# A change to a kernel

A Trainium2 kernel in raw Bass. Each change is traced through the code before it is run; then its result is given, and at the end why.

## The inputs

From the reference program:

~~~python
kernel_name = 'mk_xattn_ffn_d2_seqx_r2_41bdc3'
~~~

The reference program's inputs, by name, type and shape:

~~~text
x: float32 [8, 512, 512]
ctx_1024: float32 [8, 512, 512]
L0_xattn_Wq: float32 [512, 512]
L0_xattn_bq: float32 [512]
L0_xattn_Wk: float32 [512, 512]
L0_xattn_bk: float32 [512]
L0_xattn_Wv: float32 [512, 512]
L0_xattn_bv: float32 [512]
L0_xattn_Wo: float32 [512, 512]
L0_xattn_bo: float32 [512]
L0_ffn_Wc: float32 [512, 32, 4]
L0_ffn_bc: float32 [32, 4]
L0_ffn_W1: float32 [32, 4, 512, 32]
L0_ffn_b1: float32 [32, 4, 32]
L0_ffn_W2: float32 [32, 4, 512, 32]
L0_ffn_b2: float32 [32, 4, 512]
L1_xattn_igate_kernel: float32 [1536, 8]
L1_xattn_igate_bias: float32 [8]
L1_xattn_fgate_kernel: float32 [1536, 8]
L1_xattn_fgate_bias: float32 [8]
L1_ffn_W1: float32 [2048, 512]
L1_ffn_b1: float32 [2048]
L1_ffn_W2: float32 [512, 2048]
L1_ffn_b2: float32 [512]
~~~

## The kernel

This version passes the check below. Parts that the changes do not touch are left out, as marked.

~~~python
import numpy as np
import concourse.bass as bass
from concourse import mybir
from contextlib import ExitStack
F32 = mybir.dt.float32
BF16 = mybir.dt.bfloat16
F32R = mybir.dt.float32r
I32 = mybir.dt.int32
I16 = mybir.dt.int16
ALU = mybir.AluOpType
ACT = mybir.ActivationFunctionType
AX = mybir.AxisListType
P = 128
B, S, D = 8, 512, 512
T = S // P
C = D // P
LN_EPS = 1e-5
H0, DH0 = 16, 32
EXP, SETS, F = 32, 4, 32
# ... lines 20 to 48 left out
class Banks:
    def __init__(self, ctx, sems, nc, name, n, jobs, before=0):
        self.n = n
        self.before = [len(range(k, before, n)) for k in range(n)]
        self.per = [len(range(k, jobs, n)) for k in range(n)]
        self.t = [ctx.enter_context(nc.psum_tensor(f"{name}{k}", [P, 512], F32)) for k in range(n)]
        self.full = [sems.make(f"{name}_full{k}") for k in range(n)]
        self.free = [sems.make(f"{name}_free{k}") for k in range(n)]
    def bank(self, j):
        return self.t[j % self.n]
    def base(self, b, j):
        return 0 if b is None else b * self.per[j % self.n] + self.before[j % self.n]
    def wait_free(self, eng, b, j):
        eng.wait_ge(self.free[j % self.n], self.base(b, j) + (j // self.n + 1))
    def wait_full(self, eng, b, j):
        eng.wait_ge(self.full[j % self.n], self.base(b, j) + (j // self.n + 1))
    def wait_read(self, eng, b, j):
        eng.wait_ge(self.free[j % self.n], self.base(b, j) + (j // self.n + 2))
    def give_ahead(self, eng):
        for k in range(self.n):
            eng.sem_inc(self.free[k], 1)
class Chain:
    def __init__(self, eng, sem, b, per, before=0):
        self.eng, self.sem, self.b, self.per, self.before, self.n = eng, sem, b, per, before, 0
    def step(self, ins, apart=False):
        self.n += 1
        ins.then_inc(self.sem, 1)
        self.eng.wait_ge(self.sem, self.b * self.per + (self.before + self.n))
        if apart:
            self.n += 1
            self.eng.sem_inc(self.sem, 1)
    def close(self):
        assert self.n == self.per, (self.n, self.per)
def make_identity(nc, pool, sem, ident):
    nc.gpsimd.memset(ident[:, :], 0.0).then_inc(sem, 1)
# ... lines 84 to 86 left out
class Ring(Banks):
    def wait_free(self, eng, base, j):
        eng.wait_ge(self.free[j % self.n], base + (j // self.n + 1))
    def wait_full(self, eng, base, j):
        eng.wait_ge(self.full[j % self.n], base + (j // self.n + 1))
    def wait_read(self, eng, base, j):
        eng.wait_ge(self.free[j % self.n], base + (j // self.n + 2))
ROOT_STEPS = 12
def inverse_root(nc, step, dst, src, eps, value, square, parts=range(4)):
# ... lines 96 to 103 left out
class Norm:
    def __init__(self, ctx, sems, nc, name):
        self.nc = nc
        sb = lambda n, shape: ctx.enter_context(nc.sbuf_tensor(f"{name}_{n}", shape, F32))
        self.stats, self.mv, self.rstd = sb("stats", [P, T, 6]), sb("mv", [P, T, 2]), sb("rstd", [P, T])
        self.value, self.square = sb("value", [P, T]), sb("square", [P, T])
    def tile_stats(self, src, t):
        return self.nc.vector.bn_stats(self.stats[:, t, :], src[:, t, :])
    def moments(self, dve, chain, last):
        chain.step(last, apart=True)
        for t in range(T):
            last = self.nc.vector.bn_aggr(self.mv[:, t, :], self.stats[:, t, :])
        chain.step(last, apart=True)
    def scale(self, chain, parts=range(4)):
        inverse_root(self.nc, chain.step, self.rstd[:, :], self.mv[:, :, 1], LN_EPS, self.value[:, :], self.square[:, :], parts)
    def tile_result(self, src, dst, t):
        return self.nc.vector.tensor_scalar(dst[:, t, :], src[:, t, :], self.mv[:, t, 0:1], self.rstd[:, t:t + 1],
                                            ALU.subtract, ALU.mult)
    def on_vector(self, dve, chain, src, dst):
        for t in range(T):
            last = self.tile_stats(src, t)
        self.moments(dve, chain, last)
        self.scale(chain)
        for t in range(T):
            last = self.tile_result(src, dst, t)
        return last
def attention_phase(nc, sems, A, scratch, pool_stack_in):
    ctx = ExitStack()
    sb = lambda name, shape, dt=F32: ctx.enter_context(nc.sbuf_tensor("a_" + name, shape, dt))
    sem = lambda name: sems.make("a_" + name)
    tiled = lambda d: d.rearrange("b (t p) d -> b p t d", p=P)
    UNITS = H0 * T
    ALL = B * UNITS
    HM = P // DH0
    GROUPS = H0 // HM
    SCALE = DH0 ** -0.5
# ... lines 140 to 145 stand in the diff
    tile_of = lambda U: U % UG // HM
    head_of = lambda U: U % UNITS // UG * HM + U % HM
    PRODUCTS = ((0, 1, "Q", 1, 0), (4, 1, "K", 2, 0), (8, 1, "Q", 2, 0), (12, 1, "O", 0, -1), (16, 1, "O", 1, -1),
# ... lines 149 to 160 stand in the diff
    STEPS = ALL + PERM_AT + 2
    jobs = {k: n for n, k in enumerate(FIRST_PRODUCTS)}
    entries = {k: n for n, k in enumerate(FIRST_TURNS)}
    product_at = {g: [] for g in range(STEPS)}
    product_ended = {g: [] for g in range(-1, STEPS)}
    turn_at = {g: [] for g in range(STEPS)}
    for g in range(STEPS):
        if 1 <= g <= ALL:
            entries["P", g - 1] = len(entries)
        b, u = divmod(g, UNITS)
        for first, per, kind, n, off in PRODUCTS:
# ... lines 172 to 177 left out
        for at, kind, n, off in TURNS:
# ... lines 179 to 182 left out
    with ctx:
        w = {k: sb(k, [P, C, D]) for k in ("Wq", "Wk", "Wv", "Wo")}
        wc = sb("wc", [P, C, ES])
        biases = sb("biases", [P, 3, C])
        bq, bk, bv = (biases[:, k, :] for k in range(3))
        bo = sb("bo", [P, D])
        bc = sb("bc", [P, 1])
        tie, tie_i = sb("tie", [P, TG]), sb("tie_i", [P, TG])
# ... lines 191 to 203 stand in the diff
        rsumT = sb("rsumT", [P, S])
        attnT = sb("attnT", [P, 2, C, S])
        logit = sb("logit", [P, GB, TG])
        gmax = sb("gmax", [P, GB])
# ... lines 208 to 211 left out
        wscale, rscale = sb("wscale", [P, 2]), sb("rscale", [P, 2])
        norm0, norm1 = Norm(ctx, sems, nc, "a_norm0"), Norm(ctx, sems, nc, "a_norm1")
        work = Ring(ctx, sems, nc, "a_work", 2, 2)
        score = Ring(ctx, sems, nc, "a_score", 3, 3)
        turn = Ring(ctx, sems, nc, "a_turn", 2, 2)
        mix = Ring(ctx, sems, nc, "a_mix", 1, 1)
        loaded = sem("loaded")
        w_in = {k: sem(k + "_in") for k in w}
        x_in, x1_in, xs_read = sem("x_in"), sem("x1_in"), sem("xs_read")
        c_in = [sem(f"c_in{k}") for k in range(2)]
# ... lines 222 to 228 stand in the diff
        wide_ready = sem("wide_ready")
        x1_ready, x1_stored = sem("x1_ready"), sem("x1_stored")
        xn1_ready, xn1_stored = sem("xn1_ready"), sem("xn1_stored")
        permT_ready, permT_stored = sem("permT_ready"), sem("permT_stored")
        perm_stored = sem("perm_stored")
        dve_chain, pool_const = sem("dve_chain"), sem("pool_const")
        tie_ready, wq_ready, bo_ready, bo_full = (sem(n) for n in ("tie_ready", "wq_ready", "bo_ready", "bo_full"))
        bias_in, w_first = sem("bias_in"), {k: sem(k + "_first") for k in ("Wq", "Wk")}
        sp_parted, pe_parted, act_parted = sem("sp_parted"), sem("pe_parted"), sem("act_parted")
# ... lines 238 to 241 left out
        def stack_parts(eng, kind, M):
            b, m = divmod(M, GROUPS)
            if M >= 2:
                score.wait_full(eng, 0, (M - 1) * UG - 1)
            work.wait_read(eng, 0, jobs[kind, b, m])
            for i, part in enumerate({"K": KEY_PARTS, "Q": QUERY_PARTS}[kind]):
                for g in range(HM):
                    eng.dma_start(stack[kind][i * DH0:(i + 1) * DH0, M % 2, g, :].bitcast(F32),
                                  parts[kind][g * DH0:(g + 1) * DH0, part, :].bitcast(F32)).then_inc(stack_in[kind][M % 2], 16)
# ... lines 251 to 257 stand in the diff
                sp.dma_start(cT[:, 0], A["ctx_T"][0]).then_inc(c_in[0], 16)
                sp.dma_start(w["Wk"][:, :, 0:P], A["L0_xattn_Wk"].rearrange("(c p) n -> p c n", p=P)[:, :, 0:P]).then_inc(w_first["Wk"], 16)
                sp.dma_start(w["Wv"][:, :, :], A["L0_xattn_Wv"].rearrange("(c p) n -> p c n", p=P)).then_inc(w_in["Wv"], 16)
                sp.dma_start(w["Wk"][:, :, P:D], A["L0_xattn_Wk"].rearrange("(c p) n -> p c n", p=P)[:, :, P:D]).then_inc(w_in["Wk"], 16)
                sp.dma_start(w["Wo"][:, :, :], A["L0_xattn_Wo"].rearrange("(c p) n -> p c n", p=P)).then_inc(w_in["Wo"], 16)
                sp.dma_start(cT[:, 1], A["ctx_T"][1]).then_inc(c_in[1], 16)
                stack_parts(sp, "K", 0)
                stack_parts(sp, "K", 1)
                for b in range(B):
# ... lines 267 to 270 left out
                    if b > 0:
                        sp.wait_ge(x1_ready, b)
                        sp.dma_start(tiled(scratch["x1"])[b - 1], x1[:, :, :]).then_inc(x1_stored, 16)
                        sp.wait_ge(xn1_ready, b)
                        sp.dma_start(tiled(scratch["xn1"])[b - 1], xn1[:, :, :]).then_inc(xn1_stored, 16)
                    if b + 1 < B:
                        stack_parts(sp, "K", (b + 1) * GROUPS)
                    if b > 0:
                        sp.wait_ge(permT_ready, b)
                        sp.dma_start(scratch["permT"][b - 1], logit[:, :, :].rearrange("p g t -> p (g t)")).then_inc(permT_stored, 16)
                sp.wait_ge(x1_ready, B)
                sp.dma_start(tiled(scratch["x1"])[B - 1], x1[:, :, :]).then_inc(x1_stored, 16)
                sp.wait_ge(xn1_ready, B)
                sp.dma_start(tiled(scratch["xn1"])[B - 1], xn1[:, :, :]).then_inc(xn1_stored, 16)
                sp.wait_ge(permT_ready, B)
                sp.dma_start(scratch["permT"][B - 1], logit[:, :, :].rearrange("p g t -> p (g t)")).then_inc(permT_stored, 16)
                for stored in (x1_stored, xn1_stored, permT_stored, perm_stored):
                    sp.wait_ge(stored, 16 * B)
# ... lines 289 to 291 left out
            def _(pool):
                for ring in (work, score, turn, mix):
                    ring.give_ahead(pool)
                make_identity(nc, pool, pool_const, ident)
                nc.gpsimd.iota(tie_i[:, :], [[1, TG]], base=0, channel_multiplier=0,
                               allow_small_or_imprecise_dtypes=True).then_inc(tie_ready, 1)
                for tile, fill in ((one, 1.0), (up, ROUND), (down, -ROUND)):
                    nc.gpsimd.memset(tile[:, :], fill).then_inc(pool_const, 1)
                stack_parts(pool, "Q", 0)
# ... lines 301 to 306 stand in the diff
                        last = nc.gpsimd.tensor_tensor(x1[:, t, :], x1[:, t, :], bo[:, :], ALU.add)
                    last.then_inc(res_ready, 1)
                    if b + 1 < B:
                        stack_parts(pool, "Q", (b + 1) * GROUPS)
            @block.scalar
            def _(act):
                act.dma_start(xs[:, :, :], tiled(A["x"])[0]).then_inc(x_in, 16)
# ... lines 314 to 319 stand in the diff
                def turned(kind, b, n):
# ... lines 321 to 326 stand in the diff
                        dst = rsumT[:, :]
                    elif kind == "PM":
# ... lines 329 to 338 stand in the diff
                        return
                    j = jobs[kind, b, n]
                    work.wait_full(act, 0, j)
                    src = work.bank(j)[:, :]
                    if kind == "V":
                        nc.scalar.copy(v[:, b % 2, n, :], src).then_inc(work.free[j % 2], 1)
                    else:
                        if b or n:
                            wait_stack(act, kind, b * GROUPS + n - 1)
                        nc.scalar.activation(parts[kind][:, 0, :], src, ACT.Identity,
                                             bias={"K": bk, "Q": bq}[kind][:, n:n + 1]).then_inc(hi_ready, 1)
                def exponentials(U):
                    act.wait_ge(max_ready, U + 1)
                    if U >= 4:
                        turn.wait_full(act, 0, entries["P", U - 4])
# ... lines 354 to 359 stand in the diff
                    elif w > PIECES:
                        act.wait_ge(w_rounded, 4 * (w - PIECES))
                    act.dma_start(weights[:, :, :].rearrange("p k n -> p (k n)"), A["ffn_W"][w % PIECES]).then_inc(weights_in, 16)
# ... lines 363 to 367 left out
                def scale_weights(w, k):
# ... lines 369 to 372 left out
                    nc.scalar.activation(weights[:, k, :], weights[:, k, :], ACT.Identity, bias=up[:, :],
                                         scale=rscale[:, h:h + 1]).then_inc(w_scaled, 1)
# ... lines 375 to 380 left out
                def store_weights(w, k):
                    n = w - PIECES
                    act.wait_ge(w_rounded, 4 * n + k + 1)
                    act.dma_start(scratch["W"][n, :, k * 512:(k + 1) * 512], rounded[:, :]).then_inc(w_stored, 16)
                act.wait_ge(pool_const, 5)
                act.wait_ge(bias_in, 16)
                nc.scalar.mul(bq[:, :], bq[:, :], SCALE).then_inc(wq_ready, 1)
                act.wait_ge(w_first["Wq"], 16)
                nc.scalar.mul(w["Wq"][:, :, 0:P], w["Wq"][:, :, 0:P], SCALE).then_inc(wq_ready, 1)
                act.wait_ge(wq_ready, 2)
# ... lines 391 to 403 stand in the diff
                for g in range(STEPS):
                    b, u = divmod(g, UNITS)
                    if g < ALL:
                        exponentials(g)
                    if 1 <= g <= ALL and g % 2 == 1:
                        probs_out(nc.scalar.copy, act, g - 1)
# ... lines 410 to 413 left out
                    for job in product_ended[g - 1]:
                        product_out(*job)
                    piece, r = divmod(g, PIECE_UNITS)
                    k, rest = divmod(r - PIECE_AT, PIECE_STEP)
                    if piece < 2 * PIECES and 0 <= k < 4:
                        if rest == 0:
                            (sum_weights if piece < PIECES else scale_weights)(piece, k)
                        if rest == 2 and piece >= PIECES:
# ... lines 422 to 427 stand in the diff
                        if piece + 1 < 2 * PIECES:
                            load_weights(piece + 1)
                    if u == 26 and b + 2 < B:
                        act.wait_ge(xs_read, b + 2)
                        act.dma_start(xs[:, :, :], tiled(A["x"])[b + 2]).then_inc(x_in, 16)
                        work.wait_full(act, 0, jobs["K", b, GROUPS - 1])
                        act.dma_start(cT[:, b % 2], A["ctx_T"][b + 2]).then_inc(c_in[b % 2], 16)
                    if u == 44 and b < B:
# ... lines 436 to 438 left out
                        act.sem_inc(act_parted, 1)
                        act.dma_start(x1[:, :, :], tiled(A["x"])[b]).then_inc(x1_in, 16)
                    if u == PERM_AT and b >= 1:
                        turn.wait_read(act, 0, entries["PM", b - 1, 0])
                        act.dma_start(scratch["perm"].rearrange("(b t) p e -> b p t e", t=T)[b - 1], perm[:, :, :]).then_inc(perm_stored, 16)
            @block.vector
            def _(dve):
                dve.wait_ge(tie_ready, 1)
                nc.vector.tensor_scalar(tie[:, :], tie_i[:, :], 1e-6 / (TG - 1), None, ALU.mult).then_inc(tie_ready, 1)
                dve.wait_ge(tie_ready, 2)
                chain = Chain(dve, dve_chain, 0, 0)
                def low(kind, b, n):
                    j = jobs[kind, b, n]
# ... lines 452 to 457 stand in the diff
                                            negate=True).then_inc(max_ready, 1)
                def widen(M):
                    heads = slice(M % GROUPS * HM, M % GROUPS * HM + HM)
                    score.wait_read(dve, 0, M * UG + UG - 1)
                    chain.step(nc.vector.reciprocal(rsum[:, :, :], sums[:, heads, :]))
                    if M > 0:
                        turn.wait_full(dve, 0, entries["R", (M - 1) // GROUPS, (M - 1) % GROUPS])
                    nc.vector.tensor_copy(rwide[:, :, :, :], rsum[:, :, :].rearrange("p h t -> p t h").unsqueeze(3)
                                          .to_broadcast([P, T, HM, DH0])).then_inc(wide_ready, 1)
                def scale_mixed(M):
                    b, m = divmod(M, GROUPS)
                    turn.wait_read(dve, 0, entries["R", b, m])
                    mix.wait_full(dve, 0, M)
                    nc.vector.tensor_tensor(attnT[:, b % 2, m, :], mix.bank(M)[:, :], rsumT[:, :], ALU.mult).then_inc(mix.free[0], 1)
                def add_residual(b, t):
                    j = jobs["O", b, t]
                    if t == 0:
                        dve.wait_ge(res_ready, b + 1)
                    work.wait_full(dve, 0, j)
                    nc.vector.tensor_tensor(x1[:, t, :], work.bank(j)[:, :], x1[:, t, :], ALU.add).then_inc(work.free[j % 2], 1)
                    work.wait_read(dve, 0, j)
                    return norm1.tile_stats(x1, t)
                def choose(b):
# ... lines 481 to 484 left out
                    nc.vector.scalar_tensor_tensor(
                        logit[:, :, :], work.bank(j)[:, :].rearrange("p (g t) -> p g t", g=GB), bc[:, 0:1],
                        tie[:, :].unsqueeze(1).to_broadcast([P, GB, TG]), ALU.add, ALU.add).then_inc(work.free[j % 2], 1)
# ... lines 488 to 495 left out
                def weight_scales():
                    j = entries["SUM", SUM_BATCH, 0]
                    turn.wait_full(dve, 0, j)
                    nc.vector.tensor_scalar(wscale[:, :], turn.bank(j)[:, 0:2], 1.0 / (HID * D), 1e-5, ALU.mult, ALU.max).then_inc(turn.free[j % 2], 1)
                    turn.wait_read(dve, 0, j)
                    dve.sem_inc(rscale_ready, 1)
                    nc.vector.reciprocal(rscale[:, :], wscale[:, :]).then_inc(rscale_ready, 1)
                def clip_weights(w, k):
# ... lines 504 to 513 stand in the diff
                    b, u = divmod(g, UNITS)
                    if g + 1 < ALL:
                        maximum(g + 1)
                    if 1 <= g <= ALL and g % 2 == 0:
                        probs_out(nc.vector.tensor_copy, dve, g - 1)
                    if g > 0:
                        for job in product_ended[g - 2]:
                            if job[0] in ("K", "Q"):
# ... lines 522 to 529 left out
                    for job in product_ended[g - 1]:
                        if job[0] == "O":
                            last = add_residual(*job[1:])
                            if job[2] == T - 1:
                                norm1.moments(dve, chain, last)
                                dve.sem_inc(x1_ready, 1)
                    if b + 1 < B:
                        if u == STATS_AT:
                            dve.wait_ge(x_in, (b + 1) * 16 + 16)
                        if STATS_AT <= u < STATS_AT + T:
# ... lines 540 to 553 stand in the diff
                        if u == 39:
                            if b >= 2:
                                dve.wait_ge(xn1_stored, (b - 1) * 16)
                        if u in (40, 41):
                            for t in (2 * (u - 40), 2 * (u - 40) + 1):
                                last = norm1.tile_result(x1, xn1, t)
                        if u == 41:
                            chain.step(last)
# ... lines 562 to 565 left out
                    k, rest = divmod(r - PIECE_AT, PIECE_STEP)
# ... lines 567 to 573 left out
            def _(pe):
                pe.wait_ge(pool_const, 5)
                def scores(U):
                    M, t, g = group_of(U), tile_of(U), U % HM
                    if U % UG == 0:
                        wait_stack(pe, "K", M)
                        pe.sem_inc(pe_parted, 1)
                        wait_stack(pe, "Q", M)
                    score.wait_free(pe, 0, U)
                    nc.tensor.matmul(score.bank(U)[:, :], stack["Q"][:, M % 2, g, t * P:(t + 1) * P], stack["K"][:, M % 2, g, :],
                                     start=True, stop=True).then_inc(score.full[U % 3], 1)
                def turn_probs(U):
                    j = entries["P", U]
                    score.wait_read(pe, 0, U)
                    turn.wait_free(pe, 0, j)
                    for k in range(T):
                        last = nc.tensor.transpose(turn.bank(j)[:, k * P:(k + 1) * P], prob[:, U % 4, k * P:(k + 1) * P], ident[:, :])
                    last.then_inc(turn.full[j % 2], 1)
                def mix_values(q):
                    M, t = q // T, q % T
                    b = M // GROUPS
                    if t == 0:
                        mix.wait_free(pe, 0, M)
                        if M == 0:
                            pe.wait_ge(bo_ready, 1)
                            pe.sem_inc(pe_parted, 1)
                        if M % GROUPS == 0:
                            work.wait_read(pe, 0, jobs["V", b, T - 1])
                        pe.sem_inc(pe_parted, 1)
                    for U in (q * HM + HM - 2, q * HM + HM - 1):
                        turn.wait_read(pe, 0, entries["P", U])
                    cols = slice(t * P, (t + 1) * P)
                    for k in range(T):
# ... lines 607 to 613 stand in the diff
                    j = entries[kind, b, n]
                    cols = slice(n * P, (n + 1) * P)
                    if kind == "SUM":
                        turn.wait_free(pe, 0, j)
                        pe.wait_ge(w_total, 1)
# ... lines 619 to 633 stand in the diff
                    for t in range(T):
                        last = nc.tensor.transpose(turn.bank(j)[:, t * P:(t + 1) * P], src_of(t), ident[:, :])
                    last.then_inc(turn.full[j % 2], 1)
                def product(kind, b, n, steps):
# ... lines 638 to 647 stand in the diff
                            pe.sem_inc(pe_parted, 1)
                        if kind == "O" and n == 0:
                            mix.wait_read(pe, 0, b * GROUPS + GROUPS - 1)
                        work.wait_free(pe, 0, j)
                    lhsT_of, rhs_of = {"K": (lambda c: w["Wk"][:, c, cols], lambda c: cT[:, b % 2, c, :]),
                                       "Q": (lambda c: w["Wq"][:, c, cols], lambda c: xT[:, c, :]),
                                       "V": (lambda c: cT[:, b % 2, c, cols], lambda c: w["Wv"][:, c, :]),
                                       "O": (lambda c: attnT[:, b % 2, c, cols], lambda c: w["Wo"][:, c, :]),
                                       "L": (lambda c: wc[:, c, :], lambda c: attnT[:, b % 2, c, :])}[kind]
                    for c in steps:
                        last = nc.tensor.matmul(work.bank(j)[:, :], lhsT_of(c), rhs_of(c), start=c == 0, stop=c == C - 1)
                    if C - 1 in steps:
                        last.then_inc(work.full[j % 2], 1)
                pe.wait_ge(w_first["Wk"], 16)
                product("K", 0, 0, range(C))
# ... lines 663 to 676 stand in the diff
                for g in range(STEPS):
                    if g + AHEAD < ALL:
                        scores(g + AHEAD)
# ... lines 680 to 686 stand in the diff
                    for job in turn_at[g]:
                        turn_tiles(*job)
                    if g == 1:
                        pe.wait_ge(w_in["Wo"], 16)
                        pe.wait_ge(loaded, 16 * N_LOADS)
                        pe.wait_ge(bias_in, 16)
                        pe.sem_inc(pe_parted, 1)
# ... lines 694 to 697 left out
def experts_phase(nc, sems, A, scratch):
    ctx = ExitStack()
    sb = lambda name, shape, dt=F32: ctx.enter_context(nc.sbuf_tensor("b_" + name, shape, dt))
    sem = lambda name: sems.make("b_" + name)
# ... lines 702 to 704 left out
    CW = CH * P
    NE = 4
    GROUPS = EXP // NE
# ... lines 708 to 713 left out
    with ctx:
# ... lines 715 to 717 left out
        xn = sb("xn", [P, 2, T, CW])
# ... lines 719 to 726 left out
        work = Ring(ctx, sems, nc, "b_work", 6, 6)
# ... lines 728 to 737 left out
        sp_parted, pe_parted, act_parted = (sem(n) for n in ("sp_parted", "pe_parted", "act_parted"))
        with nc.Block() as block:
            @block.sync
            def _(sp):
                res_d = scratch["res"].rearrange("g (e s) d -> e g s d", s=SETS)
                perm_d = scratch["perm"].rearrange("(b t) p e -> b p t e", t=T)
                def load_rows(h, b):
# ... lines 745 to 749 left out
                    sp.dma_start(xn[:, m % 2], tiled(scratch["xn1"])[b, :, :, h * CW:(h + 1) * CW]).then_inc(xn_in[m % 2], 16)
# ... lines 751 to 939 left out
def tail_phase(nc, sems, A, scratch, out):
    ctx = ExitStack()
    sb = lambda name, shape, dt=F32: ctx.enter_context(nc.sbuf_tensor("c_" + name, shape, dt))
    sem = lambda name: sems.make("c_" + name)
# ... lines 944 to 949 left out
    FG = 32
# ... lines 951 to 1051 left out
    def items(order):
        first, period, rest = order
        for kind, n, m in first:
# ... lines 1055 to 1059 left out
        for kind, n, off in rest:
            yield kind, B + off, n
    job, count = {}, {"work": 0, "mix": 0, "ff": 0}
    for kind, m, n in items(PE_ORDER):
# ... lines 1064 to 1066 left out
    with ctx:
        ident, identb = sb("ident", [P, P]), sb("identb", [P, P], BF16)
# ... lines 1069 to 1075 left out
        wscale = sb("wscale", [P, 2])
# ... lines 1077 to 1080 left out
        xn = sb("xn", [P, T, D])
        xT, cT = sb("xT", [P, C, S]), sb("cT", [P, C, S])
# ... lines 1083 to 1098 left out
        mv, rstd = [sb(f"mv{k}", [P, T, 2]) for k in range(2)], [sb(f"rstd{k}", [P, T]) for k in range(2)]
# ... lines 1100 to 1108 left out
        work = Ring(ctx, sems, nc, "c_work", 3, 3)
# ... lines 1110 to 1118 left out
        xn_ready, xT_ready = sem("xn_ready"), sem("xT_ready")
# ... lines 1120 to 1135 left out
        dve_chain, act_chain, pool_chain = sem("dve_chain"), sem("act_chain"), sem("pool_chain")
        identb_ready, gkv_ready = sem("identb_ready"), sem("gkv_ready")
        pe_parted, pool_parted, sp_parted, dve_parted, act_parted = (
            sem(n) for n in ("pe_parted", "pool_parted", "sp_parted", "dve_parted", "act_parted"))
# ... lines 1140 to 1142 left out
        cols = lambda t: slice(t * P, (t + 1) * P)
# ... lines 1144 to 1146 left out
        def wait_full(eng, kind, m, n, k=0):
            ring = {"work": work, "mix": mix, "ff": ff}[BANKS_OF[kind][0]]
            ring.wait_full(eng, 0, job[kind, m, n] + k)
        def wait_read(eng, kind, m, n, k=0):
            ring = {"work": work, "mix": mix, "ff": ff}[BANKS_OF[kind][0]]
            ring.wait_read(eng, 0, job[kind, m, n] + k)
        with nc.Block() as block:
# ... lines 1154 to 1240 left out
            def _(pool):
# ... lines 1242 to 1247 left out
                chain = Chain(pool, pool_chain, 0, 0)
# ... lines 1249 to 1312 left out
            def _(act):
# ... lines 1314 to 1322 left out
                chain = Chain(act, act_chain, 0, 0)
# ... lines 1324 to 1348 left out
                def normalize(k, m):
# ... lines 1350 to 1356 left out
                    for t in range(T):
                        nc.scalar.activation(xn[:, t, :], x[:, m % NX, t, :], ACT.Identity, bias=nmr[k][:, t:t + 1],
                                             scale=rstd[k][:, t:t + 1]).then_inc((xn_ready, xh_ready)[k], 1)
                def round_tokens(m):
                    act.wait_ge(xr_ready, m + 1)
                    for t in range(T):
                        nc.scalar.activation(xn[:, t, :], xn[:, t, :], ACT.Identity, bias=rndo[:, :],
                                             scale=xr[:, t:t + 1]).then_inc(xround_ready, 1)
# ... lines 1365 to 1377 left out
                def logs(m):
                    if m > 0:
                        wait_full(act, "ROWS", m - 1, 0)
                    row = gate_rows[:, 0, :]
# ... lines 1382 to 1405 left out
                def round_hidden(f, t):
                    act.wait_ge(hscale_ready, f * T + t + 1)
                    nc.scalar.activation(hidden(f, t), hidden(f, t), ACT.Identity, bias=rndo[:, :],
                                         scale=hr[:, t:t + 1]).then_inc(hround_ready, 1)
# ... lines 1410 to 1449 left out
            def _(dve):
# ... lines 1451 to 1455 left out
                chain = Chain(dve, dve_chain, 0, 0)
# ... lines 1457 to 1461 left out
                def tile_stats(k, m, t):
                    return nc.vector.bn_stats(stats[k][:, t, :], x[:, m % NX, t, :])
                def moments(k, m):
                    if m > 0:
                        dve.wait_ge((xn_ready, xh_ready)[k], m * T)
                    for t in range(T):
                        last = nc.vector.bn_aggr(mv[k][:, t, :], stats[k][:, t, :])
                    step(last)
                    seed(k, m, mv[k][:, :, 1], LN_EPS, value[k][:, :], rstd[k][:, :])
# ... lines 1471 to 1481 left out
                def rows(m):
                    row = lambda k: gate_rows[:, k, :]
# ... lines 1484 to 1509 left out
                def columns(m):
# ... lines 1511 to 1517 left out
                    turned = work.bank(j)[:, 0:3 * P].rearrange("p (a t h) -> p a t h", a=3, h=FG)
# ... lines 1519 to 1651 left out
            def _(pe):
# ... lines 1653 to 1663 left out
                def scatter(m, t):
# ... lines 1665 to 1677 left out
                    for part in (b2h, b2l):
                        last = nc.tensor.matmul(bank[:, :], permT[:, t * P:(t + 1) * P], part[:, :], start=False, stop=part is b2l,
                                                skip_group_check=True)
# ... lines 1681 to 1685 left out
                def gates(m):
# ... lines 1687 to 1691 left out
                    for part, src in ((gkv, cT), (gk, xT)):
                        if src is xT:
                            pe.wait_ge(xT_ready, (m + 1) * C)
                        for c in range(C):
                            for k in range(2):
                                for t in range(T):
                                    last = nc.tensor.matmul(bank[t * FG:(t + 1) * FG, k * P:(k + 1) * P], part[:, c, k, :], src[:, c, cols(t)],
                                                            start=src is cT and c == 0 and k == 0, stop=src is xT and c == C - 1,
                                                            skip_group_check=True)
# ... lines 1701 to 1730 left out
                def pair_mix(m, p):
                    j = job["MIX", m, p]
                    for k in range(2):
                        wait_read(pe, "SCO", m, p, k)
                        mix.wait_free(pe, 0, j + k)
                        pe.sem_inc(pe_parted, 1)
# ... lines 1737 to 1741 left out
                    for i in range(1, T):
                        for k in range(2):
                            last = nc.tensor.matmul(mix.bank(j + k)[:, i * DV:(i + 1) * DV], xg[half(k), p % 2, cols(i - 1)],
                                                    state[half(k), p % 2, i - 1, :], start=False, stop=True, skip_group_check=True)
                            if i == T - 1:
                                last.then_inc(mix.full[(j + k) % 2], 1)
# ... lines 1748 to 1752 left out
                def up(f, t):
                    if t == 0:
# ... lines 1755 to 1758 left out
                        pe.sem_inc(pe_parted, 1)
                    for k in range(UP_JOBS):
# ... lines 1761 to 1765 left out
                        last.then_inc(ff.full[j % 3], 1)
# ... lines 1767 to 1770 left out
                def down(f, t):
                    for k in range(HT_JOBS):
                        wait_read(pe, "HT", f, t, k)
                    pe.sem_inc(pe_parted, 1)
# ... lines 1775 to 1778 left out
                    last.then_inc(ff.full[j % 3], 1)
# ... lines 1780 to 1799 left out
                        turn_hidden(m, n)
                    else:
                        down(m, n)
def build(nc, A, out):
# ... lines 1804 to 1810 stand in the diff
            attention_phase(nc, sems, A, scratch, pool_stack_in)
        with Semaphores(nc) as sems:
            experts_phase(nc, sems, A, scratch)
        with Semaphores(nc) as sems:
            tail_phase(nc, sems, A, scratch, out)
INPUTS = ["x", "ctx_1024", "L0_xattn_Wq", "L0_xattn_Wk", "L0_xattn_Wv", "L0_xattn_Wo", "L0_xattn_bo", "L0_ffn_Wc", "L0_ffn_bc", "L0_ffn_b2",
          "L1_ffn_b1", "L1_ffn_b2"]
def laid_out(inputs):
    ctx, w1, b1, w2 = (inputs[k] for k in ("ctx_1024", "L0_ffn_W1", "L0_ffn_b1", "L0_ffn_W2"))
    up, down = inputs["L1_ffn_W1"], inputs["L1_ffn_W2"]
    NE, PASSES = 4, 2
    kernels, biases = np.zeros((P, 3 * C, 2, 32), np.float32), np.zeros((T, 32, 2), np.float32)
    for k, gate in enumerate(("i", "f")):
        kernels[:, :, k, 0:H1] = inputs[f"L1_xattn_{gate}gate_kernel"].reshape(3 * C, P, H1).transpose(1, 0, 2)
        biases[:, 0:H1, k] = inputs[f"L1_xattn_{gate}gate_bias"]
    return {
# ... lines 1827 to 1832 stand in the diff
        "experts_W2": w2.transpose(0, 1, 3, 2).reshape(EXP, SETS * F, D),
        "experts_b1": b1.reshape(EXP, SETS * F).transpose(1, 0),
        "ffn_W": np.concatenate((up.transpose(1, 0).reshape(C, P, HID),
                         down.transpose(1, 0).reshape(C, HC // C, P, D).transpose(0, 2, 1, 3).reshape(C, P, HID))),
    }
def kernel(**inputs):
# ... lines 1839 to 1841 left out
    arrays, A = {}, {}
    inputs = {k: np.asarray(a) for k, a in inputs.items()}
    for name, a in list((k, inputs[k]) for k in INPUTS) + list(laid_out(inputs).items()):
        a = np.ascontiguousarray(a)
        arrays["in_" + name] = a
        A[name] = nc.dram_tensor("in_" + name, a.shape, mybir.dt.from_np(a.dtype), kind="ExternalInput").ap()
# ... lines 1848 to 1851 left out
~~~

## The check

Each version is built for the chip and then run in the instruction-level simulator with its race detector on. The run must end, and the outputs must be finite and agree with the reference within bounds. A version can fail by a data race, a semaphore race, a deadlock, NaN or inf, wrong values, a read of memory that it has not written, or a refusal by the build. The simulator fills memory that was never written with NaN and refuses most reads of bytes that still belong to an earlier tile.

## Change 1, to the kernel above

~~~diff
--- before.py
+++ after.py
@@ -140,6 +140,7 @@
     UG = HM * T
     AHEAD = 2
     MIX_AT = HM + 2
+    SLOTS = 2 * HM + 2
     QUERY_PARTS, KEY_PARTS = (0, 0, 1, 1), (0, 1, 0, 1)
     batch_of = lambda U: U // UNITS
     group_of = lambda U: U // UG
@@ -149,12 +150,11 @@
                 (20, 1, "K", 3, 0), (24, 1, "Q", 3, 0), (28, 1, "O", 2, -1), (32, 1, "O", 3, -1), (36, 1, "V", 0, 1),
                 (40, 1, "K", 0, 1), (44, 1, "Q", 0, 1), (48, 2, "L", 0, -1), (50, 1, "V", 1, 1), (54, 1, "V", 2, 1),
                 (58, 1, "V", 3, 1), (62, 2, "K", 1, 1))
-    TURNS = ((1, "R", 3, -1), (17, "R", 0, 0), (33, "R", 1, 0), (35, "XT", 0, 1), (37, "XT", 1, 1), (39, "XT", 2, 1), (41, "XT", 3, 1),
-             (43, "NT", 0, -1), (45, "NT", 1, -1), (46, "NT", 2, -1), (47, "NT", 3, -1), (49, "R", 2, 0), (54, "PM", 0, -1),
+    TURNS = ((1, "R", 3, -1), (17, "R", 0, 0), (23, "NM", 0, 1), (33, "R", 1, 0), (43, "NT", 0, -1), (45, "NT", 1, -1), (46, "NT", 2, -1), (47, "NT", 3, -1), (49, "R", 2, 0), (54, "PM", 0, -1),
              (58, "SUM", 0, 0))
-    FIRST_TURNS = [("XT", 0, c) for c in range(C)]
-    FIRST_PRODUCTS = [("K", 0, 0), ("V", 0, 0), ("V", 0, 1), ("Q", 0, 0), ("V", 0, 2), ("V", 0, 3), ("K", 0, 1)]
-    STATS_AT, SCALE_AT, RESULT_AT = 13, 17, 21
+    FIRST_TURNS = [("NM", 0, 0)]
+    FIRST_PRODUCTS = [("K", 0, 0)] + [("V", 0, t) for t in range(T)] + [("K", 0, 1), ("Q", 0, 0)]
+    STATS_AT, SCALE_AT, COLUMNS_AT, ROWS_AT = 13, 17, 21, 26
     CHOICE_AT, PERM_AT = 51, 57
     PIECE_UNITS, PIECE_AT, PIECE_STEP = ALL // (2 * PIECES), 8, 4
     PIECE_OUT, SUM_BATCH = 24, B // 2 - 1
@@ -191,13 +191,14 @@
         ident = sb("ident", [P, P])
         xs = sb("xs", [P, T, D])
         x1 = sb("x1", [P, T, D])
-        xn, xn1 = sb("xn", [P, T, D]), sb("xn1", [P, T, D])
+        xn1 = sb("xn1", [P, T, D])
+        norm_cols, norm_turned, norm_rows = sb("norm_cols", [P, 2, T]), sb("norm_turned", [2 * T, P]), sb("norm_rows", [P, 2, S])
         xT, cT = sb("xT", [P, C, S]), sb("cT", [P, 2, C, S])
         parts = {"Q": sb("q_parts", [P, 2, S], F32R), "K": sb("k_parts", [P, 2, S], F32R)}
         stack = {"Q": sb("q_stack", [P, 2, HM, S], F32R), "K": sb("k_stack", [P, 2, HM, S], F32R)}
         v = sb("v", [P, 2, T, H0 * DH0])
         prob = sb("prob", [P, 4, S])
-        probT = sb("probT", [P, 2, HM, T, P])
+        probT = sb("probT", [P, SLOTS, T, P])
         negmax = sb("negmax", [P, UNITS])
         sums, rsum = sb("sums", [P, H0, T]), sb("rsum", [P, HM, T])
         rwide = sb("rwide", [P, T, HM, DH0])
@@ -222,7 +223,10 @@
         weights_in, w_summed, w_total, rscale_ready = sem("weights_in"), sem("w_summed"), sem("w_total"), sem("rscale_ready")
         w_scaled, w_clipped, w_rounded = sem("w_scaled"), sem("w_clipped"), sem("w_rounded")
         w_stored, wscale_stored = sem("w_stored"), sem("wscale_stored")
-        res_ready, xn_ready = sem("res_ready"), sem("xn_ready")
+        res_ready, norm_ready = sem("res_ready"), sem("norm_ready")
+        norm_turned_ready, norm_stored, norm_in, xT_in, xT_ready = (
+            sem(n) for n in ("norm_turned_ready", "norm_stored", "norm_in", "xT_in", "xT_ready"))
+        pool_chain = sem("pool_chain")
         hi_ready = sem("hi_ready")
         stack_in = {"Q": pool_stack_in, "K": [sem(f"K_stack_in{k}") for k in range(2)]}
         max_ready = sem("max_ready")
@@ -251,7 +255,7 @@
         with nc.Block() as block:
             def probs_out(copy, eng, U):
                 turn.wait_full(eng, 0, entries["P", U])
-                copy(probT[:, U // HM % 2, U % HM, :, :],
+                copy(probT[:, U % SLOTS, :, :],
                      turn.bank(entries["P", U])[:, :].rearrange("p (k q) -> p k q", k=T)).then_inc(turn.free[entries["P", U] % 2], 1)
             @block.sync
             def _(sp):
@@ -301,6 +305,13 @@
                 for b in range(B):
                     for m in (1, 2, 3):
                         stack_parts(pool, "Q", b * GROUPS + m)
+                    if b + 1 < B:
+                        pool.wait_ge(xT_in, (b + 2) * 16)
+                        pool.wait_ge(norm_in, (b + 2) * 16)
+                        row = lambda k: norm_rows[:, k, :].unsqueeze(1).to_broadcast([P, C, S])
+                        nc.gpsimd.tensor_tensor(xT[:, :, :], xT[:, :, :], row(0), ALU.subtract).then_inc(pool_chain, 1)
+                        pool.wait_ge(pool_chain, b + 1)
+                        nc.gpsimd.tensor_tensor(xT[:, :, :], xT[:, :, :], row(1), ALU.mult).then_inc(xT_ready, 1)
                     pool.wait_ge(bo_ready, 1)
                     pool.wait_ge(x1_in, b * 16 + 16)
                     for t in range(T):
@@ -314,6 +325,7 @@
                 act.dma_start(w["Wq"][:, :, 0:P], A["L0_xattn_Wq"].rearrange("(c p) n -> p c n", p=P)[:, :, 0:P]).then_inc(w_first["Wq"], 16)
                 act.dma_start(biases[:, :, :].rearrange("p k c -> p (k c)"), A["biases"]).then_inc(bias_in, 16)
                 act.dma_start(w["Wq"][:, :, P:D], A["L0_xattn_Wq"].rearrange("(c p) n -> p c n", p=P)[:, :, P:D]).then_inc(w_in["Wq"], 16)
+                act.dma_start(xT[:, :, :], A["x_T"][0]).then_inc(xT_in, 16)
                 act.dma_start(bo[:, :], A["L0_xattn_bo"].partition_broadcast(P)).then_inc(loaded, 16)
                 act.dma_start(bc[:, :], A["L0_ffn_bc"].rearrange("e (s o) -> (e s) o", o=1)).then_inc(loaded, 16)
                 act.dma_start(wc[:, :, :], A["L0_ffn_Wc"].rearrange("(c p) e s -> p c (e s)", p=P)).then_inc(loaded, 16)
@@ -321,6 +333,13 @@
                     j = entries[kind, b, n]
                     turn.wait_full(act, 0, j)
                     src = turn.bank(j)[:, :]
+                    if kind == "NM":
+                        if b:
+                            act.wait_ge(norm_stored, b * 16)
+                        nc.scalar.copy(norm_turned[:, :], turn.bank(j)[0:2 * T, 0:P]).then_inc(turn.free[j % 2], 1)
+                        turn.wait_read(act, 0, j)
+                        act.dma_start(scratch["norm"][b], norm_turned[:, :]).then_inc(norm_stored, 16)
+                        return
                     if kind == "R":
                         if b or n:
                             mix.wait_read(act, 0, b * GROUPS + n - 1)
@@ -329,10 +348,8 @@
                         if b:
                             act.wait_ge(perm_stored, b * 16)
                         dst = perm[:, :, :].rearrange("p a b -> p (a b)")
-                    elif kind == "NT":
+                    else:
                         dst = attnT[:, b % 2, n, :]
-                    else:
-                        dst = xT[:, n, :]
                     nc.scalar.copy(dst, src).then_inc(turn.free[j % 2], 1)
                 def product_out(kind, b, n):
                     if kind in ("O", "L"):
@@ -354,6 +371,13 @@
                     u = U % UNITS
                     nc.scalar.activation(prob[:, U % 4, :], score.bank(U)[:, :], ACT.Exp, bias=negmax[:, u:u + 1],
                                          accum_out=sums[:, head_of(U), tile_of(U):tile_of(U) + 1]).then_inc(score.free[U % 3], 1)
+                def load_norm(b):
+                    act.wait_ge(norm_stored, (b + 1) * 16)
+                    if b:
+                        act.wait_ge(xT_ready, b)
+                    act.sem_inc(act_parted, 1)
+                    act.dma_start(norm_rows[:, :, :].rearrange("p k s -> p (k s)"),
+                                  scratch["norm"][b].rearrange("k p -> (k p)").partition_broadcast(P)).then_inc(norm_in, 16)
                 def load_weights(w):
                     if PIECES >= w > 0:
                         act.wait_ge(w_summed, 4 * w)
@@ -391,13 +415,13 @@
                 product_out("K", 0, 0)
                 for t in range(T // 2):
                     product_out("V", 0, t)
-                for c in range(C):
-                    turned("XT", 0, c)
-                product_out("Q", 0, 0)
+                turned("NM", 0, 0)
+                load_norm(0)
+                for t in range(T // 2, T):
+                    product_out("V", 0, t)
                 act.wait_ge(w_in["Wq"], 16)
                 nc.scalar.mul(w["Wq"][:, :, P:D], w["Wq"][:, :, P:D], SCALE).then_inc(wq_ready, 1)
-                for t in range(T // 2, T):
-                    product_out("V", 0, t)
+                product_out("Q", 0, 0)
                 act.wait_ge(xs_read, 1)
                 act.dma_start(xs[:, :, :], tiled(A["x"])[1]).then_inc(x_in, 16)
                 load_weights(0)
@@ -422,6 +446,11 @@
                             round_weights(piece, k)
                         if rest == 3 and piece >= PIECES:
                             store_weights(piece, k)
+                    if u == ROWS_AT and b + 1 < B:
+                        load_norm(b + 1)
+                    if u == C * 7 and b + 1 < B:
+                        work.wait_full(act, 0, jobs["Q", b, GROUPS - 1])
+                        act.dma_start(xT[:, :, :], A["x_T"][b + 1]).then_inc(xT_in, 16)
                     if r == PIECE_OUT and piece < 2 * PIECES:
                         if piece == PIECES:
                             act.dma_start(scratch["wscale"], wscale[:, :]).then_inc(wscale_stored, 16)
@@ -452,6 +481,12 @@
                     dve.wait_ge(hi_ready, b * (2 * GROUPS) + (2 * n + (kind == "Q") + 1))
                     nc.vector.scalar_tensor_tensor(parts[kind][:, 1, :], work.bank(j)[:, :], {"K": bk, "Q": bq}[kind][:, n:n + 1],
                                                    parts[kind][:, 0, :].bitcast(F32), ALU.add, ALU.subtract).then_inc(work.free[j % 2], 1)
+                def norm_columns(b):
+                    if b:
+                        turn.wait_full(dve, 0, entries["NM", b - 1, 0])
+                    nc.vector.tensor_copy(norm_cols[:, 0, :], norm0.mv[:, :, 0])
+                    chain.step(nc.vector.tensor_copy(norm_cols[:, 1, :], norm0.rstd[:, :]))
+                    dve.sem_inc(norm_ready, 1)
                 def maximum(U):
                     score.wait_full(dve, 0, U)
                     nc.vector.tensor_reduce(negmax[:, U % UNITS:U % UNITS + 1], score.bank(U)[:, :], AX.X, ALU.max,
@@ -504,10 +539,18 @@
                     dve.wait_ge(w_scaled, 4 * (w - PIECES) + k + 1)
                     nc.vector.tensor_scalar(weights[:, k, :], weights[:, k, :], ROUND - 1.0, ROUND + 1.0, ALU.max, ALU.min).then_inc(w_clipped, 1)
                 dve.wait_ge(x_in, 16)
-                norm0.on_vector(dve, chain, xs, xn).then_inc(xn_ready, 1)
-                dve.wait_ge(xn_ready, 1)
+                for t in range(T):
+                    last = norm0.tile_stats(xs, t)
+                norm0.moments(dve, chain, last)
                 dve.sem_inc(xs_read, 1)
+                norm0.scale(chain)
+                norm_columns(0)
                 low("K", 0, 0)
+                dve.wait_ge(xT_in, 16)
+                dve.wait_ge(norm_in, 16)
+                row = lambda k: norm_rows[:, k, :].unsqueeze(1).to_broadcast([P, C, S])
+                chain.step(nc.vector.tensor_tensor(xT[:, :, :], xT[:, :, :], row(0), ALU.subtract))
+                nc.vector.tensor_tensor(xT[:, :, :], xT[:, :, :], row(1), ALU.mult).then_inc(xT_ready, 1)
                 low("Q", 0, 0)
                 maximum(0)
                 for g in range(STEPS):
@@ -540,14 +583,11 @@
                             last = norm0.tile_stats(xs, u - STATS_AT)
                         if u == STATS_AT + T - 1:
                             norm0.moments(dve, chain, last)
+                            dve.sem_inc(xs_read, 1)
                         if SCALE_AT <= u < SCALE_AT + 4:
                             norm0.scale(chain, (u - SCALE_AT,))
-                        if RESULT_AT <= u < RESULT_AT + T:
-                            last = norm0.tile_result(xs, xn, u - RESULT_AT)
-                        if u == RESULT_AT + T - 1:
-                            chain.step(last)
-                            dve.sem_inc(xn_ready, 1)
-                            dve.sem_inc(xs_read, 1)
+                        if u == COLUMNS_AT:
+                            norm_columns(b + 1)
                     if b >= 1:
                         if u in (37, 38):
                             norm1.scale(chain, (2 * (u - 37), 2 * (u - 37) + 1))
@@ -607,7 +647,7 @@
                         for g in range(HM):
                             h = M % GROUPS * HM + g
                             last = nc.tensor.matmul(mix.bank(M)[g * DH0:(g + 1) * DH0, cols], v[:, b % 2, k, h * DH0:(h + 1) * DH0],
-                                                    probT[:, q % 2, g, k, :], start=k == 0, stop=k == T - 1, skip_group_check=True)
+                                                    probT[:, (q * HM + g) % SLOTS, k, :], start=k == 0, stop=k == T - 1, skip_group_check=True)
                     if t == T - 1:
                         last.then_inc(mix.full[0], 1)
                 def turn_tiles(kind, b, n):
@@ -619,15 +659,19 @@
                         nc.tensor.matmul(turn.bank(j)[:, 0:2], one[:, :].to_broadcast([P, P]), w_sum[:, :],
                                          start=True, stop=True).then_inc(turn.full[j % 2], 1)
                         return
-                    if kind == "XT" and n == 0:
-                        pe.wait_ge(xn_ready, b + 1)
-                    elif kind == "NT" and n == 0:
+                    if kind == "NM":
+                        turn.wait_free(pe, 0, j)
+                        pe.wait_ge(norm_ready, b + 1)
+                        nc.tensor.transpose(turn.bank(j)[0:2 * T, 0:P], norm_cols[:, :, :].rearrange("p k t -> p (k t)"),
+                                            ident[:, :]).then_inc(turn.full[j % 2], 1)
+                        return
+                    if kind == "NT" and n == 0:
                         pe.wait_ge(xn1_ready, b + 1)
                     elif kind == "R":
                         pe.wait_ge(wide_ready, b * GROUPS + n + 1)
                     elif kind == "PM":
                         pe.wait_ge(permT_ready, b + 1)
-                    src_of = {"XT": lambda t: xn[:, t, cols], "NT": lambda t: xn1[:, t, cols],
+                    src_of = {"NT": lambda t: xn1[:, t, cols],
                               "R": lambda t: rwide[:, t, :, :].rearrange("p h d -> p (h d)"),
                               "PM": lambda t: logit[:, t * 4:(t + 1) * 4, :].rearrange("p g t -> p (g t)")}[kind]
                     turn.wait_free(pe, 0, j)
@@ -638,10 +682,13 @@
                     j = jobs[kind, b, n]
                     cols = slice(n * P, (n + 1) * P)
                     if 0 in steps:
-                        turned = {("Q", 0): "XT", ("L", 0): "NT"}.get((kind, n))
+                        turned = {("L", 0): "NT"}.get((kind, n))
                         if turned:
                             for c in (C - 2, C - 1):
                                 turn.wait_read(pe, 0, entries[turned, b, c])
+                            pe.sem_inc(pe_parted, 1)
+                        if kind == "Q" and n == 0:
+                            pe.wait_ge(xT_ready, b + 1)
                             pe.sem_inc(pe_parted, 1)
                         if kind in ("K", "V") and n == 0:
                             pe.wait_ge(c_in[b % 2], (b // 2 + 1) * 16)
@@ -663,14 +710,13 @@
                 pe.wait_ge(w_in["Wv"], 16)
                 for t in range(T // 2):
                     product("V", 0, t, range(C))
-                for c in range(C):
-                    turn_tiles("XT", 0, c)
-                pe.wait_ge(wq_ready, 2)
-                product("Q", 0, 0, range(C))
+                turn_tiles("NM", 0, 0)
                 for t in range(T // 2, T):
                     product("V", 0, t, range(C))
                 pe.wait_ge(w_in["Wk"], 16)
                 product("K", 0, 1, range(C))
+                pe.wait_ge(wq_ready, 2)
+                product("Q", 0, 0, range(C))
                 for U in range(AHEAD):
                     scores(U)
                 pe.wait_ge(wq_ready, 3)
@@ -680,7 +726,8 @@
                     if 1 <= g <= ALL:
                         turn_probs(g - 1)
                     q, rest = divmod(g - MIX_AT, HM)
-                    if rest == 0 and 0 <= q < ALL // HM:
+                    if rest == 0 and q % 2 == 1 and 0 <= q < ALL // HM:
+                        mix_values(q - 1)
                         mix_values(q)
                     for kind, b, n, steps in product_at[g]:
                         product(kind, b, n, steps)
@@ -1804,7 +1851,7 @@
     scratch = {k: nc.dram_tensor("scratch_" + k, shape, BF16 if k == "W" else F32).ap() for k, shape in (
         ("x1", (B, S, D)), ("xn1", (B, S, D)), ("permT", (B, ES, S)), ("perm", (B * T, P, ES)),
         ("res", (G, ES, D)), ("m", (B, H1, S)), ("g", (B, H1, (T - 1) * P)), ("W", (PIECES, P, HID)),
-        ("wscale", (P, 2)))}
+        ("wscale", (P, 2)), ("norm", (B, 2 * T, P)))}
     with Semaphores(nc) as pool_sems:
         pool_stack_in = [pool_sems.make(f"a_Q_stack_in{k}") for k in range(2)]
         with Semaphores(nc) as sems:
@@ -1827,6 +1874,7 @@
         "biases": np.stack([inputs["L0_xattn_b" + k].reshape(C, P) for k in ("q", "k", "v")]).transpose(2, 0, 1).reshape(P, 3 * C),
         "gate_kernels": kernels.reshape(P, 3 * C * 2 * 32),
         "gate_biases": biases.reshape(T * 32, 2),
+        "x_T": inputs["x"].reshape(B, S, C, P).transpose(0, 3, 2, 1),
         "ctx_T": ctx.reshape(B, S, C, P).transpose(0, 3, 2, 1),
         "experts_W1": w1.reshape(EXP // NE, NE, SETS, PASSES, C // PASSES, P, F).transpose(3, 0, 5, 1, 2, 4, 6).reshape(
             PASSES, EXP // NE, P, NE * SETS * (C // PASSES) * F),
~~~

### Trace

1. The diff, hunk by hunk:
   - `SLOTS = 2 * HM + 2` is 10.
   - TURNS drops XT and gains `(23, "NM", 0, 1)`. FIRST_TURNS is one entry, and FIRST_PRODUCTS is K00, V0..V3, K01, Q00.
   - `xn` goes. `norm_cols`, `norm_turned` and `norm_rows` arrive, and `probT` has 10 slots.
   - Semaphores: `xn_ready` is replaced by `norm_ready`, `norm_stored`, `norm_in`, `xT_in`, `xT_ready`, `pool_chain` and an unused one.
   - Pool gets two in-place ops on `xT`.
   - ACT gets the `x_T` load, an NM branch, `load_norm`, and a reload at u=28.
   - DVE gets `norm_columns` and the first normalization.
   - PE gets the NM transpose, a Q wait on `xT_ready`, a new prologue order and paired `mix_values`.
   - DRAM gets `scratch["norm"]` and input `x_T`.

2. Layout. `x.reshape(B,S,C,P).transpose(0,3,2,1)` is (B,P,C,S), matching `xT`. `norm_cols` (p,k,t) turned gives row k*4+t, column p. Flattened, it is k*512+t*128+p, which is token s in row k of `norm_rows` [P,2,512]. The values are (x-mean)*rstd, as before. The transpose output is [8,128] from [128,8] with a 128x128 identity, inside one PSUM bank, and ACT reads exactly `[0:8, 0:128]`. No unwritten byte is read.

3. probT slots. Does U+10 overwrite a slot before its mix? Mixes run at g=6+4q with q odd: g=10 reads U 0..7, g=18 reads 8..15, and g=514 reads 504..511 (STEPS is 571). U=10 goes to slot 0. Its transposes are issued at g=11, after the mix of g=10, and `probs_out` waits for their `turn.full`. The Trainium skill's TensorE page says matmuls complete in program order, so that mix has finished. At g=18 the written U are 8..17, ten distinct slots. Both sides index by U%10.

4. Mix waits. `mix_values(q-1)` waits for the frees of U=4q-2 and 4q-1, one copied by ACT and one by DVE. Each of those queues is FIFO, so the earlier copies are covered. The group still ends at g=16M+18, and the next starts at 16M+26 instead of 16M+22, so `mix.free` is no tighter. Within a tile the k=0 start clears only the quadrant of head g, and tiles run one after another, so accumulation is intact.

5. Prologue work ring, two banks. Jobs are K00=0, V0=1, V1=2, V2=3, V3=4, K01=5, Q00=6. PE issues them in that order with NM after V1. V1 needs K00 free. DVE gives it in `low("K",0,0)`, after `norm_columns(0)`, which needs only `xs`. ACT does K00, V0, V1, NM, `load_norm(0)`, V2, V3, Q00. The NM transpose needs `norm_ready` 1, present by then. Q00 needs `xT_ready` 1, from DVE after `xT_in` 16 and `norm_in` 16. ACT waits for neither of those. No cycle.

6. The first loop trip is tighter. Q01 is job 7, bank 1, whose previous holder is now K01, and K01 is released by DVE only at g=1 through `product_ended[g - 2]`. Does PE block DVE? PE at g=0 issues `scores(2)` before the product. DVE at g=1 needs `maximum(2)`, which that score feeds, then `hi_ready` 3. ACT gives that at g=0 from `product_ended[-1]`, after `exponentials(0)` and K stack 0. DVE copies no probabilities at odd g. So DVE frees K01 and PE continues. The fill of `product_ended[-1]` is on left-out lines; the schedule entry (62, 2, K, 1, 1) puts K01 there by its own arithmetic.

7. `hi_ready` order: K00=1, Q00=2, K01=3, as `2*n + (kind == "Q") + 1` expects. SP's `stack_parts("K", 1)` waits for K01's read, freed at g=1; scores of group 0 do not need it.

8. xT over batches. The reload at u=28 waits for `work.full` of Q,b,3, issued at u=24..27, the last Q reader, so PE has finished. Pool waits `xT_in` and `norm_in` at (b+2)*16: batch 0 needs 32 and 32, and b=6 needs 128 and 128. Loads are 1+7=8 each, which matches. The first Pool op is waited through `pool_chain` b+1 before the second, and the second gives `xT_ready` b+2. Q(b+1,0) at u=44 waits for b+2. The last Pool trip has b=6, and b=7 skips.

9. Do two producers of `xT_ready` race? DVE gives 1. ACT issues norm load 1 only after `xT_ready` >= 1, and Pool waits for that load. The increments are ordered, and the same wait protects `norm_rows` from overwriting under a reader.

10. norm buffers. `norm_cols` is rewritten after `turn.full` of NM b-1. Its last copy is stepped before `norm_ready`. `norm_turned` is rewritten after `norm_stored` b*16, and its DMA waits through `turn.wait_read` for the ACT copy. The DRAM read waits `norm_stored` (b+1)*16. Each DMA has its full count before the next, heeding the DMA page's warning on shared semaphores.

11. xs. `xs_read` now follows `moments`, which steps after `bn_stats`, and nothing else reads `xs`. Counts are 1, then b+2 at u=16, and ACT at u=26 asks b+2. `norm0.mv` and `rstd` are read at u=21, after the scale parts at 17..20, and rewritten only next batch.

12. Pool progress. Q stack m=3 waits for score 64b+31 (PE at u=29) and Q3's release, neither of which needs the new `xT`. ACT at u=26 waits for the norm store from the turn at u=23. The handler loop is on left-out lines, but ACT follows PE by about a step. Then x1 at u=44 and Q stack b+1 after u=44 follow. No cycle shows.

13. Space per partition. Removed: 8192. Added: 4096 (probT), 32, 512, 4096. Net +544. Visible and inferable buffers: 32768 weights, 4916 constants including ident, 24576 xs/x1/xn1, 8192 xT, 16384 cT, 8192 parts, 32768 stacks, 16384 v, 8192 prob, 20480 probT, 576 negmax/sums/rsum, 4096 rwide/rsumT, 16384 attnT, 2112 logit/gmax, 4640 norm tiles, 352 norms. That is 201012. Inferred perm 2048, weights 8192 and rounded 1024 give about 212276, against 212992 if 208 KiB is usable. It fits narrowly; left-out lines 208 to 211 could change it.

14. Operand legality. Pool works on SBUF only, fp32, with a step-0 middle dimension as input. ACT reads PSUM and writes SBUF. The new DMAs touch only SBUF and DRAM.

15. Forecast: no printed line yields a fault. The riskiest accesses are the in-place `xT` update, closed by `work.wait_full` on Q3 with the `xT_in`/`norm_in` waits, and the K01/Q01 bank order, closed by `scores(g + AHEAD)` preceding the product. The remaining doubt is the narrow SBUF total. A pass is expected.

Verdict before the run: it passes the check (chance of passing: 82 in 100).

### Result

The version passed the check. It also gave the right result on a Trainium2 chip.

## Why change 1 passed

A near version deadlocked:

~~~text
DeadlockException: Deadlock detected!
simulate(): machine quiescent with 35 timeline(s) still parked — deadlock:
  core 0 I-1383: parked on SemWait { wait: SyncWait { sync_type: semaphore, id: 102, ant_name: Some("a_work_full0"), wait_mode: sem_ge_imm, wait_value: Some(2), wait_reg: None }, receive_overhead_ns: 8 }
  core 0 I-4344: parked on SemWait { wait: SyncWait { sync_type: semaphore, id: 141, ant_name: Some("a_norm_in"), wait_mode: sem_ge_imm, wait_value: Some(16), wait_reg: None }, receive_overhead_ns: 7 }
[cut]
~~~

From that version to this one:

~~~diff
--- before.py
+++ after.py
@@ -546,4 +546,5 @@
                 norm0.scale(chain)
                 norm_columns(0)
+                low("K", 0, 0)
                 dve.wait_ge(xT_in, 16)
                 dve.wait_ge(norm_in, 16)
@@ -551,5 +552,4 @@
                 chain.step(nc.vector.tensor_tensor(xT[:, :, :], xT[:, :, :], row(0), ALU.subtract))
                 nc.vector.tensor_tensor(xT[:, :, :], xT[:, :, :], row(1), ALU.mult).then_inc(xT_ready, 1)
-                low("K", 0, 0)
                 low("Q", 0, 0)
                 maximum(0)
~~~

The near version broke the order in the vector prologue. `work` has two banks, and the PE order puts K00, V0 and V1 in jobs 0, 1 and 2, so V1 reuses bank 0 and waits for K00's release. That release is the `then_inc` inside `low("K", 0, 0)`. On ACT, `load_norm(0)` comes after `product_out("V", 0, 1)` and `turned("NM", 0, 0)`, and only it raises `norm_in`.

The passing version calls `low("K", 0, 0)` after `norm_columns(0)` and before `dve.wait_ge(norm_in, 16)`, so bank 0 is free before the vector queue blocks.

The near version put that call after both `xT` operations. DVE then waits for `norm_in` >= 16, the DMA waits behind ACT's V1 output, ACT waits for V1's product, and PE waits for the bank that DVE has not released. The message shows two ends of this cycle: `a_work_full0` at 2, the value for job 2 (2 // 2 + 1), likely ACT, and `a_norm_in` at 16, likely DVE. The rule comes from the code: an in-order queue must not wait on something that needs a release standing later in that same queue.

The trace in hindsight. The forecast was right. Step 5 decided it: "V1 needs K00 free" and DVE gives it in `low("K",0,0)`, after `norm_columns(0)`, "which needs only `xs`". It does not say outright that this call stands before the `norm_in` wait, but the diff shows it, and the near run confirms that this order matters. One step is incomplete: the list in step 13 leaves out the printed `wscale` and `rscale`, 8 bytes each, so its totals are at least 16 bytes too low, which does not change the fit. The slot, semaphore and schedule counts recompute, as does +544, and the sizes that step 13 lists do add up to 201012 and 212276 bytes. The pass settles the doubt about the SBUF fit and the absence of a cycle in step 12. Step 13's perm, weights and rounded sizes were inferred, and step 12 rested partly on the left-out handler loop; step 6 derived the K01 entry from the printed schedule. Step 15 named other places as riskiest than the one the near version broke.

To carry over. When a change puts a wait for a DMA result into an engine's prologue, trace which PSUM bank releases the DMA's issuer depends on, and check that this engine issues those releases before the wait.
